# A change to a kernel

A Trainium2 kernel in raw Bass. Each change is traced through the code before it is run; then its result is given, and at the end why.

## The inputs

From the reference program:

~~~python
kernel_name = 'mk_sandwich_d1_jaxref_r8_51b853'
_drawn_inputs = setup_inputs
def setup_inputs(seed: int=0):
    np.random.seed(seed)
    _w = jnp.asarray
    def _L0_attn_setup():
        import jax, jax.numpy as jnp
        import numpy as np
        import math
        D_MODEL = 128
        NUM_HEADS = 16
        D_HEAD = D_MODEL // NUM_HEADS
        BATCH = 4
        SEQ = 256
        def _trunc_normal(key, shape, sd):
            return sd * jax.random.truncated_normal(key, -3.0, 3.0, shape, dtype=jnp.float32)
        key = jax.random.key(seed)
        kx, kq, kk, kv, ko = jax.random.split(key, 5)
        sd = (2.0 / (NUM_HEADS * D_HEAD + D_MODEL)) ** 0.5
        x = jax.random.normal(kx, (BATCH, SEQ, D_MODEL), dtype=jnp.float32)
        WQ = _trunc_normal(kq, (NUM_HEADS, D_HEAD, D_MODEL), sd)
        WK = _trunc_normal(kk, (NUM_HEADS, D_HEAD, D_MODEL), sd)
        WV = _trunc_normal(kv, (NUM_HEADS, D_HEAD, D_MODEL), sd)
        WO = _trunc_normal(ko, (NUM_HEADS, D_MODEL, D_HEAD), sd)
        return {'x': x, 'WQ': WQ, 'WK': WK, 'WV': WV, 'WO': WO}
    _L0_attn_in = _L0_attn_setup()
    def _L0_ffn_setup():
        import jax, jax.numpy as jnp
        import numpy as np
        E, D, F = (8, 128, 512)
        B, S = (4, 256)
        def _layernorm(x, g, b, eps=1e-05):
            mu = jnp.mean(x, axis=-1, keepdims=True)
            var = jnp.var(x, axis=-1, keepdims=True)
            return (x - mu) * jax.lax.rsqrt(var + eps) * g + b
        key = jax.random.key(seed)
        ks = jax.random.split(key, 5)
        return {'input_features': jax.random.normal(ks[0], (B, S, D), jnp.float32), 'centroids': jax.random.normal(ks[1], (E, D), jnp.float32) * 0.1, 'ln_g': jnp.ones((E, D), jnp.float32), 'ln_b': jnp.zeros((E, D), jnp.float32), 'w1': jax.random.normal(ks[2], (E, F, D), jnp.float32) * (1.0 / np.sqrt(D).astype(np.float32)), 'b1': jnp.zeros((E, F), jnp.float32), 'w2': jax.random.normal(ks[3], (E, D, F), jnp.float32) * (1.0 / np.sqrt(F).astype(np.float32)), 'b2': jnp.zeros((E, D), jnp.float32)}
    _L0_ffn_in = _L0_ffn_setup()
    _d = {'L0_attn_x': _L0_attn_in['x'], 'L0_attn_WQ': _L0_attn_in['WQ'], 'L0_attn_WK': _L0_attn_in['WK'], 'L0_attn_WV': _L0_attn_in['WV'], 'L0_attn_WO': _L0_attn_in['WO'], 'L0_ffn_centroids': _L0_ffn_in['centroids'], 'L0_ffn_ln_g': _L0_ffn_in['ln_g'], 'L0_ffn_ln_b': _L0_ffn_in['ln_b'], 'L0_ffn_w1': _L0_ffn_in['w1'], 'L0_ffn_b1': _L0_ffn_in['b1'], 'L0_ffn_w2': _L0_ffn_in['w2'], 'L0_ffn_b2': _L0_ffn_in['b2']}
    _x0 = _d['L0_attn_x']
    _d['L0_attn_x'] = jax.random.normal(jax.random.fold_in(jax.random.key(seed), 1), (16, 256, 128), dtype=_x0.dtype)
    del _x0
    return _d
def setup_inputs(seed=0):
    import zlib
    import numpy as np
    out = dict(_drawn_inputs(seed))
    spreads = {'L0_ffn_ln_g': (1.0, 0.2),
     'L0_ffn_ln_b': (0.0, 0.368),
     'L0_ffn_b1': (0.0, 0.375),
     'L0_ffn_b2': (0.0, 0.271)}
    factors = {}
    for name, (base, spread) in spreads.items():
        noise = np.random.default_rng([zlib.crc32(name.encode()), seed]).standard_normal(out[name].shape)
        drawn = base * np.exp(spread * noise) if base else spread * noise
        out[name] = jnp.asarray(drawn.astype(out[name].dtype))
    for name, factor in factors.items():
        out[name] = (out[name] * factor).astype(out[name].dtype)
    return out
~~~

## The kernel

This version passes the check below. Parts that the changes do not touch are left out, as marked.

~~~python
from contextlib import ExitStack
import numpy as np
import concourse.bass as bass
from concourse import mybir
ALU = mybir.AluOpType
ACT = mybir.ActivationFunctionType
AX_X = mybir.AxisListType.X
F32 = mybir.dt.float32
BF16 = mybir.dt.bfloat16
I32 = mybir.dt.int32
U32 = mybir.dt.uint32
P = 128
EPS = 1e-5
NEG = -1e30
class Nth:
    def __init__(self, k, trip=None, unroll=1):
        self.k, self.trip, self.unroll = k, trip, unroll
    def plus(self, n):
        return Nth(self.k + n, self.trip, self.unroll)
    def times(self, a, b=0):
        return a * self.k + b if self.trip is None else self.trip * (self.unroll * a) + (a * self.k + b)
# ... lines 22 to 29 left out
    def pick(self, table, width=1, step=1, b=0):
        at = self.times(step, b)
        if self.trip is None:
            return table[:, at:at + width]
        return table[:, bass.ds(at, width)]
def sandwich_kernel(nc, x, attn_w, w1t, w2t, ln_cols, b1_cols, b2, cent_t, out):
    B, SEQ, D = x.shape
    NH = 16
    DH = D // NH
    E, _, F = w1t.shape
    NT = B * SEQ // P
# ... lines 41 to 43 left out
    ST = NT + E - 1
    TOK, ALPHA, MEAN, VAR, RSTD, SHFT = range(2 * D, 2 * D + 6)
    ROW = 2 * D + 6
    CAP = (NT + 1) * P
    SP1 = F + 2 + FC
    assert D == P and SEQ == 2 * P and B % 2 == 0
    RING = 3
    UB, UT = 3, 8
# ... lines 52 to 56 left out
    with ExitStack() as ctx:
        def sb(name, shape, dt=F32):
            return ctx.enter_context(nc.sbuf_tensor(name, shape, dt))
# ... lines 60 to 67 left out
        cent = sb("cent", [P, E])
# ... lines 69 to 71 left out
        before = sb("before", [P, P])
        ones = sb("ones", [P, P])
        mhalf = sb("mhalf", [P, NT])
        x_all = sb("x_all", [P, NT, D])
# ... lines 76 to 78 left out
        mvx = sb("mvx", [P, NT, 2])
        vex = sb("vex", [P, NT])
        rsx = sb("rsx", [P, NT])
        stx = sb("stx", [P, NT, 6])
# ... lines 83 to 105 left out
        fT = sb("fT", [P, 2, P])
        aff = sb("aff", [P, NT, E])
        amax = sb("amax", [P, NT])
        eneg = sb("eneg", [P, NT])
        down = sb("down", [P, E])
        steps = sb("steps", [P, NT])
        slots = sb("slots", [P, ST])
        starts = sb("starts", [P, E])
        hotk = sb("hotk", [P, NT, E])
# ... lines 115 to 120 stand in the diff
        tokid = sb("tokid", [P, NT], I32)
        cnt = sb("cnt", [P, E])
        ends = sb("ends", [P, E], I32)
        above = sb("above", [P, E, NT])
        ntile = sb("ntile", [P, 4, E])
        over = sb("over", [P, 2, ST, E])
        skip = sb("skip", [P, E])
        esel = sb("esel", [P, ST])
# ... lines 129 to 131 left out
        def carve(table, *shapes):
            flat = table[:].rearrange("p a b c d -> p (a b c d)" if len(table.shape) == 5 else
                                      "p a b c -> p (a b c)" if len(table.shape) == 4 else "p a b -> p (a b)")
            at, views = 0, []
            for shape in shapes:
                n = int(np.prod(shape))
                view = flat[:, at:at + n]
# ... lines 139 to 142 left out
                views.append(view)
                at += n
# ... lines 145 to 151 left out
        ids = sb("ids", [P, 2], I32)
        nbz = sb("nbz", [P, 2])
        S = ps("S", [P, 2, 512])
        ST0 = ps("ST0", [P, 4, SEQ])
        ST1 = ps("ST1", [P, 4, P])
        O = ps("O", [P, 2, 2, SEQ])
        M = ps("M", [P, 512])
        names = ("w_attn w_cent w_ffn x_in x_rest qzero kone ids_r consts pmem vmem vones "
# ... lines 160 to 167 stand in the diff
        aug_in = [sem(f"aug_in{p}") for p in range(RING)]
        sh_w = [sem(f"sh_w{h}") for h in (0, 1)]
        sh_in = [sem(f"sh_in{h}") for h in (0, 1)]
        FIRST_SCAT = (UB + 1 - 2) % RING
        scat = [sem(f"scat{p}") for p in range(RING)]
        xs_in = [sem(f"xs_in{p}") for p in range(UT)]
        out_s = [sem(f"out_s{p}") for p in (0, 1)]
        STATS = [(0, 2 * RING), (2 * RING, 4 * RING), (4 * RING, NT // 2 + 2 * RING), (NT // 2 + 2 * RING, NT)]
        block = ctx.enter_context(nc.Block())
        LAST = B - 1
# ... lines 178 to 187 left out
        def iterations(eng, step):
            first = UB + 1
            trips = (B - 3 - first) // UB
            for i in range(first):
                step(Nth(i))
            with eng.Fori(0, trips) as trip:
                for k in range(UB):
                    step(Nth(first + k, trip, UB))
            for i in range(first + trips * UB, B + 4):
# ... lines 197 to 207 left out
        def tile(t, stage):
            n = t.plus(stage)
            return n if t.trip is not None or 0 <= n.k < ST else None
        def expert(eng, t):
            return eng.value_load(t.pick(eidx)[0:1], min_val=0, max_val=E - 1)
        def at(i, stage):
            b = i.plus(stage)
            return b if 0 <= b.k <= LAST else None
        @block.sync
        def _(sp):
# ... lines 218 to 220 left out
            sp.dma_start(x_all[:, 2 * RING:NT, :], xv[:, 2 * RING:NT, :]).then_inc(s["x_rest"], 16)
# ... lines 222 to 256 left out
            def step(i):
                if b := at(i, 0):
                    shift(b, 1)
                if b := at(i, 2):
                    parts_out(b)
                if b := at(i, 2):
                    parts_in(b)
                if b := at(i, 1):
                    shift(b, 0)
                if i.trip is None and i.k <= B:
                    e = i.k if i.k <= UB else i.k - (B + 1 - E)
# ... lines 268 to 270 left out
                if i.k == 0:
                    sp.dma_start(cent[:, :], cent_t).then_inc(s["w_cent"], 16)
# ... lines 273 to 277 left out
            sp.wait_ge(s["ends_d"], 1)
            for e in range(E):
                end = sp.value_load(ends[0:1, e:e + 1], min_val=e * CAP, max_val=(e + 1) * CAP - P)
                sp.dma_start(xs_dram[bass.ds(end, P), :], fill[:, :]).then_inc(s["pads"], 16)
            sp.wait_ge(s["rt"], 1)
            for p in range(RING):
                sp.wait_ge(scat[p], 32 * len(range(p, B, RING)) + 16 * (p == FIRST_SCAT))
            sp.wait_ge(s["pads"], 16 * E)
            def rows_in(t):
                q = t.slot(UT)
                row = sp.value_load(t.pick(rows_at)[0:1], min_val=0, max_val=E * CAP)
# ... lines 289 to 302 left out
        def _(pool):
# ... lines 304 to 318 left out
            g.memset(before[:, :], 1.0).then_inc(s["pmem"], 1)
            g.memset(ones[:, :], 1.0).then_inc(s["consts"], 1)
# ... lines 321 to 324 left out
            g.affine_select(out=before[:, :], in_=before[:, :], compare_op=ALU.is_gt, fill=0.0, base=0,
# ... lines 326 to 332 left out
            def select(i, gr):
                v = p0[:, gr % 2, :, 0:P]
                wait_fixed(pool, s["exp0"], i.times(NG, gr + 1))
                g.affine_select(out=v, in_=v, compare_op=ALU.is_ge, fill=0.0, base=0,
                                pattern=[[0, 4], [1, P]], channel_multiplier=-1).then_inc(s["sel0"], 1)
                wait_fixed(pool, s["exp1"], i.times(NG, gr + 1))
                v = p1[:, gr % 2]
                g.affine_select(out=v, in_=v, compare_op=ALU.is_ge, fill=0.0, base=0,
                                pattern=[[0, 4], [1, P]], channel_multiplier=-1).then_inc(s["sel1"], 1)
            def power(b, n):
                pool.wait_ge(s["ln_ve"], b.times(3, n + 1))
                dst = rs_ln[:, n] if n < 2 else pay[:, b.slot(RING), :, RSTD]
                g.tensor_tensor(dst, ve_ln[:, n], mhalf[:, 0:2], op=ALU.pow).then_inc(s["ln_rs"], 1)
            def number(b):
                wait_fixed(pool, s["x2_d"], b.times(1, 1))
                g.tensor_copy(pay[:, b.slot(RING), :, TOK].bitcast(I32), b.pick(tokid, 2, 2)).then_inc(s["id_in"], 1)
            def scatter(b, t):
                p = b.slot(RING)
                if t == 0:
                    wait_fixed(pool, s["ln_sh"], b.times(1, 1))
                    wait_fixed(pool, s["id_in"], b.times(1, 1))
                    wait_fixed(pool, s["al_d"], b.times(1, 1))
                    wait_fixed(pool, s["pos_d"], b.times(1, 1))
                g.indirect_dma_start(out=xs_dram, out_offset=bass.IndirectOffsetOnAxis(ap=pos[:, p, t:t + 1].bitcast(U32), axis=0),
                                     in_=pay[:, p, t, :], in_offset=None).then_inc(scat[p], 16)
# ... lines 358 to 362 left out
            g.iota(tokid[:, :], [[P, NT]], base=0, channel_multiplier=1).then_inc(s["ids_r"], 1)
            g.memset(fill[:, :], 0.0).then_inc(s["ids_r"], 1)
            g.iota(fill_at[:, :], [[0, 1]], base=E * CAP, channel_multiplier=1).then_inc(s["ids_r"], 1)
            for table, by, base in ((down, -1, E), (steps, P, 0), (slots, 1, 0), (starts, CAP, 0), (run[:, 0], CAP // P, 0)):
# ... lines 367 to 369 left out
            g.iota(fill[:, TOK:TOK + 1].bitcast(I32), [[0, 1]], base=NT * P, channel_multiplier=1).then_inc(s["ids_r"], 1)
            pool.wait_ge(s["ids_r"], 4)
            g.indirect_dma_start(out=xs_dram, out_offset=bass.IndirectOffsetOnAxis(ap=fill_at[:, 0:1].bitcast(U32), axis=0),
                                 in_=fill[:, :], in_offset=None).then_inc(scat[FIRST_SCAT], 16)
            low(Nth(2))
            def step(i):
                t, ln, last = at(i, 0), at(i, -2), at(i, -4)
                if t:
                    select(t, 0)
# ... lines 379 to 396 stand in the diff
                if b := at(i, 3):
                    low(b)
            iterations(pool, step)
            def leave(t):
                p = t.slot(2)
                wait_fixed(pool, s["zo_d"], t.times(1, 1))
                g.indirect_dma_start(out=out.rearrange("b t d -> (b t) d"),
                                     out_offset=bass.IndirectOffsetOnAxis(ap=ids[:, p:p + 1].bitcast(U32), axis=0),
                                     in_=zo[:, p, :], in_offset=None, bounds_check=NT * P - 1, oob_is_err=False)\
# ... lines 406 to 417 left out
        def _(act):
            a = nc.scalar
            def xnT_out(b):
                p = b.slot(RING)
                act.wait_ge(s["xnT_r"], b.times(1, 1))
                if b.follows(RING):
                    act.wait_ge(s["v_r"], b.times(1, 1 - RING))
                a.activation(xnT[:, p], M[:, 0:SEQ], ACT.Copy).then_inc(s["xnT_d"], 1)
            def high(b):
                p = b.slot(RING)
                act.wait_ge(s["qk_r"], b.times(1, 1))
                if b.follows(RING):
                    act.wait_ge(qk_w[p], b.turns(RING, 16))
                a.activation(part(p, 0), M[:, :].rearrange("p (s t) -> p s t", s=2), ACT.Copy).then_inc(s["hi_d"], 1)
            def middle(b):
                p = b.slot(RING)
                act.wait_ge(s["r1_d"], b.times(1, 1))
                a.activation(part(p, 1), res1[:, :, :], ACT.Copy).then_inc(s["mid_d"], 1)
            def shift_out(b, half):
# ... lines 437 to 440 left out
                a.activation(nmT[:, p, half], M[:, 0:P // 2].bitcast(BF16)[0:32, 0:P], ACT.Copy).then_inc(s["sh_d"], 1)
# ... lines 442 to 446 left out
            def v_out(b):
# ... lines 448 to 453 left out
                a.activation(vaug[:, p, :, :, 0:DH], M[:, 0:SEQ].rearrange("p (t h d) -> p t h d", t=2, d=DH),
                             ACT.Copy).then_inc(s["v_d"], 1)
# ... lines 456 to 463 left out
            def o_out(i, half):
# ... lines 465 to 467 left out
                a.activation(oT[:, 2 * half:2 * half + 2], O[:, half], ACT.Copy).then_inc(s["o_ev"], 1)
            def onT_out(i):
                act.wait_ge(s["onT_r"], i.times(1, 1))
                if i.follows(1):
                    act.wait_ge(s["y_r"], i.times(1))
                a.activation(onT[:, :], M[:, 0:SEQ], ACT.Copy).then_inc(s["onT_d"], 1)
            def y_out(i):
                act.wait_ge(s["y_r"], i.times(1, 1))
                if i.follows(RING):
                    act.wait_ge(s["yn_d"], i.times(1, 1 - RING))
                a.activation(yb[:, i.slot(RING)], M[:, 0:SEQ].rearrange("p (t d) -> p t d", t=2), ACT.Copy).then_inc(s["y_d"], 1)
# ... lines 479 to 489 stand in the diff
            for n in (0, 1):
                xnT_out(Nth(n))
                high(Nth(n))
                middle(Nth(n))
                if n == 0:
                    v_out(Nth(n))
            xnT_out(Nth(2))
            shift_out(Nth(0), 0)
# ... lines 498 to 526 stand in the diff
                    v_out(nxt)
                if t:
                    exp_near(t, 3)
                if old:
# ... lines 531 to 540 stand in the diff
                    middle(new)
            iterations(act, step)
            def normalise(t):
                q = t.slot(UT)
                act.wait_ge(xs_in[q], t.turns(UT, 16, 16))
                if t.follows(2):
                    act.wait_ge(s["xsT_r"], t.times(1, -1))
                a.activation(nh[:, t.slot(2)], xs[:, q, 0:D], ACT.Identity, scale=xs[:, q, RSTD:RSTD + 1],
# ... lines 549 to 556 left out
            def enter(t):
# ... lines 558 to 562 left out
                a.activation(nT[:, p], (M, ST1[:, 0])[p][:, 0:P], ACT.Identity, scale=w1s[:, p, F:F + 1],
# ... lines 564 to 583 left out
        def _(pe):
            mm = nc.tensor.matmul
            m_free = [[]]
            def take_m():
                for name, value in m_free[0]:
                    pe.wait_ge(s[name], value)
            def transpose_x(b):
                take_m()
                pe.wait_ge(s["xn_r"], b.times(1, 1))
                for t in (0, 1):
                    last = nc.tensor.transpose(M[:, t * P:(t + 1) * P], xn[:, b.slot(RING), t], ident[:, :])
                last.then_inc(s["xnT_r"], 1)
                m_free[0] = [("xnT_d", b.times(1, 1))]
            def project_qk(b):
                take_m()
                pe.wait_ge(s["xnT_d"], b.times(1, 1))
                for w in (0, 1):
                    last = mm(M[:, w * SEQ:(w + 1) * SEQ], wat[:, w], xnT[:, b.slot(RING)], start=True, stop=True)
                last.then_inc(s["qk_r"], 1)
                m_free[0] = [("hi_d", b.times(1, 1)), ("r1_d", b.times(1, 1))]
            def project_v(b):
                take_m()
                for t in (0, 1):
                    last = mm(M[:, t * P:(t + 1) * P], xnT[:, b.slot(RING), t * P:(t + 1) * P], wat[:, 2],
                              start=True, stop=True)
                last.then_inc(s["v_r"], 1)
                m_free[0] = [("v_d", b.times(1, 1))]
            def transpose_shift(b, half):
                take_m()
                pe.wait_ge(s["nm_d"], b.times(2, half + 1))
                nc.tensor.transpose(M[:, 0:P // 2].bitcast(BF16)[0:32, 0:P],
                                    nmp[:, b.slot(RING), half].rearrange("p c r -> p (c r)"), identb[:, :]).then_inc(s["shT_r"], 1)
                m_free[0] = [("sh_d", b.times(2, half + 1))]
            def scores_by_query(b, gr, u):
                p = b.slot(RING)
                n = 3 * gr + u
                if n == 0:
                    pe.wait_ge(aug_in[p], b.turns(RING, 96, 96))
                if b.k > 0 or n >= 2:
                    pe.wait_ge(s["red"], b.times(12, n - 1))
                bank = S[:, n % 2]
                q, k = qaug[0:SHIFT, p], kaug[0:SHIFT, p]
                if u == 0:
                    mm(bank, identb[:, :], causal[:, :, :], start=True, stop=False)
                    for j in range(4):
                        h = 4 * gr + j
                        last = mm(bank[:, j * P:(j + 1) * P], q[:, h, 0:P], k[:, h, 0:P], start=False, stop=(j == 3))
                else:
                    mm(bank.rearrange("p (j c n) -> p j c n", j=2, c=2)[:, :, 1], identb[:, :], causal[:, 0:2],
                       start=True, stop=False)
                    for j in range(2):
                        h = 4 * gr + 2 * (u - 1) + j
                        for kb in (0, 1):
                            last = mm(bank[:, j * SEQ + kb * P:j * SEQ + (kb + 1) * P], q[:, h, P:SEQ],
                                      k[:, h, kb * P:(kb + 1) * P], start=False, stop=(j == 1 and kb == 1))
                last.then_inc(s["s_r"], 1)
            def scores_near(i, gr):
# ... lines 641 to 645 left out
                for j in range(4):
                    h = 4 * gr + j
                    last = mm(ST0[:, j], kaug[:, p, h, 0:P], qaug[:, p, h], start=True, stop=True)
                last.then_inc(s["st0_r"], 1)
            def scores_far(i, gr):
# ... lines 651 to 653 left out
                for j in range(4):
                    h = 4 * gr + j
                    last = mm(ST1[:, j], kaug[:, p, h, P:SEQ], qaug[:, p, h, P:SEQ], start=True, stop=True)
                last.then_inc(s["st1_r"], 1)
            def weigh_values(i, gr):
# ... lines 659 to 664 left out
                for j in range(4):
                    mm(O[32 * j:32 * j + 32, gr // 2, gr % 2, :], vaug[:, p, 0, 4 * gr + j], p0[:, gr % 2, j],
                       start=True, stop=False)
                pe.wait_ge(s["sel1"], i.times(NG, gr + 1))
                for j in range(4):
                    last = mm(O[32 * j:32 * j + 32, gr // 2, gr % 2, P:SEQ], vaug[:, p, 1, 4 * gr + j], p1[:, gr % 2, j],
                              start=False, stop=True)
                last.then_inc(s["pv"], 1)
            def transpose_o(i, qb):
                take_m()
                pe.wait_ge(s["o_ev"], i.times(2, 2))
                for gr in range(NG):
                    last = nc.tensor.transpose(M[:, gr * P:(gr + 1) * P], oT[:, gr, qb * P:(qb + 1) * P], ident[:, :])
                last.then_inc(s["otr_r"], 1)
                m_free[0] = [("on_d", i.times(2, qb + 1))]
            def transpose_on(i):
                take_m()
                pe.wait_ge(s["on_d"], i.times(2, 2))
                for qb in (0, 1):
                    last = nc.tensor.transpose(M[:, qb * P:(qb + 1) * P], on[:, qb].rearrange("p h v -> p (h v)"), ident[:, :])
                last.then_inc(s["onT_r"], 1)
                m_free[0] = [("onT_d", i.times(1, 1))]
            def project_o(i):
                take_m()
                for qb in (0, 1):
                    last = mm(M[:, qb * P:(qb + 1) * P], onT[:, qb * P:(qb + 1) * P], wat[:, 3], start=True, stop=True)
                last.then_inc(s["y_r"], 1)
                m_free[0] = [("y_d", i.times(1, 1))]
            def transpose_f(i):
                take_m()
                pe.wait_ge(s["f_d"], i.times(1, 1))
                for t in (0, 1):
# ... lines 697 to 718 stand in the diff
                transpose_x(Nth(n))
                project_qk(Nth(n))
                if n == 0:
                    project_v(Nth(n))
            transpose_x(Nth(2))
            pe.wait_ge(s["consts"], 6)
            for gr in range(NG):
                for u in range(3):
                    scores_by_query(Nth(0), gr, u)
                if gr == 1:
                    transpose_shift(Nth(0), 0)
                if gr == 2:
# ... lines 731 to 739 stand in the diff
                        scores_near(t, gr)
                    if nxt:
                        scores_by_query(nxt, gr, 0)
                    if gr == 0 and t:
                        transpose_shift(t, 1)
                    if gr == 1 and old:
                        transpose_o(old, 0)
                    if gr == 2 and nxt:
                        transpose_shift(nxt, 0)
                    if gr == 3 and old:
                        transpose_on(old)
                    if t:
# ... lines 752 to 779 stand in the diff
            pe.wait_ge(s["rt"], 1)
            def enter(t):
                p = t.slot(2)
                pe.wait_ge(s["nh_d"], t.times(1, 1))
                if t.follows(2):
                    pe.wait_ge(s["nT_d"], t.times(1, -1))
                nc.tensor.transpose((M, ST1[:, 0])[p][:, 0:P], nh[:, p], ident[:, :]).then_inc(s["xsT_r"], 1)
            def up(t):
                p = t.slot(2)
                pe.wait_ge(s["nT_d"], t.times(1, 1))
                for c in range(FC):
                    if t.follows(2) and c % 2 == 0:
                        pe.wait_ge(s["hd_d" if c else "ha_d"], t.times(1, -1))
                    last = mm(hidden(p, c), w1s[:, p, c * P:(c + 1) * P], nT[:, p], start=True, stop=True)
                    if c % 2:
                        last.then_inc(s["h_r"], 1)
            def down_(t):
# ... lines 797 to 801 left out
                for c in range(FC):
                    if c == FC // 2:
                        pe.wait_ge(s["hd_d"], t.times(1, 1))
                    last = mm(O[:, p, 0, 0:D], hs[:, p, c], w2_tab[:, bass.ds(e * (FC * D) + c * D, D)],
# ... lines 806 to 816 left out
        def _(dve):
            v = nc.vector
            def x_stats(n, k=None):
# ... lines 820 to 822 left out
                for t in range(lo, hi):
                    ins = v.bn_stats(stx[:, t], x_all[:, t])
                    if t == STATS[n][1] - 1:
                        ins.then_inc(s["st_x"], 1)
# ... lines 827 to 841 left out
            def normalise_x(b):
# ... lines 843 to 845 left out
                for t in (0, 1):
                    src = b.pick(x_all, 1, 2, t).rearrange("p o d -> p (o d)")
                    last = v.tensor_scalar(xn[:, p, t], src, b.pick(mvx, 1, 2, t)[:, :, 0], b.pick(rsx, 1, 2, t),
                                           ALU.subtract, ALU.mult)
                last.then_inc(s["xn_r"], 1)
            def residue(b):
                dve.wait_ge(s["hi_d"], b.times(1, 1))
                if b.follows(1):
                    dve.wait_ge(s["parts_d"], b.times(1))
                v.tensor_tensor(res1[:, :, :], M[:, :].rearrange("p (s t) -> p s t", s=2), part(b.slot(RING), 0),
                                ALU.subtract).then_inc(s["r1_d"], 1)
# ... lines 857 to 866 left out
            def maxima_and_stats(i, b, gr, u):
                maxima(b, gr, u)
                if i.k < 2:
                    x_stats(i.k + 2, 3 * gr + u)
            def shift_parts(b, half):
                p = b.slot(RING)
                src = nmf[:, p, 8 * half:8 * half + 8].rearrange("p h q -> p (h q)")
                dve.wait_ge(s["red"], b.times(12, 6 * half + 6))
                if b.follows(RING):
                    dve.wait_ge(s["shT_r"], b.times(2, half + 1 - 2 * RING))
                v.tensor_copy(nmp[:, p, half, 0], src).then_inc(s["nm_hi"], 1)
                dve.wait_ge(s["nm_hi"], b.times(2, half + 1))
                v.tensor_tensor(nmp[:, p, half, 1], src, nmp[:, p, half, 0], ALU.subtract).then_inc(s["nm_d"], 1)
            def divide(i, qb):
                mo = M[:, :].rearrange("p (h n) -> p h n", n=32)
# ... lines 882 to 894 left out
            def ln_stats(b, n):
                wait_fixed(dve, s[("y_d", "x2_d", "f_d")[n]], b.times(1, 1))
                for t in (0, 1):
                    last = v.bn_stats(st_ln[:, n, t], ln_src(b, n)(t))
                last.then_inc(s["ln_st"], 1)
            def ln_aggregate(b, n):
                wait_fixed(dve, s["ln_st"], b.times(3, n + 1))
# ... lines 902 to 904 left out
                last.then_inc(s["ln_ag"], 1)
            def ln_variance(b, n):
                dve.wait_ge(s["ln_ag"], b.times(3, n + 1))
                var = mv_ln[:, n, :, 1] if n < 2 else pay[:, b.slot(RING), :, VAR]
                v.tensor_scalar_add(ve_ln[:, n], var, EPS).then_inc(s["ln_ve"], 1)
            def ln_apply(b, n, dst, done):
                dve.wait_ge(s["ln_rs"], b.times(3, n + 1))
                for t in (0, 1):
                    last = v.tensor_scalar(dst(t), ln_src(b, n)(t), mv_ln[:, n, t, 0:1], rs_ln[:, n, t:t + 1],
                                           ALU.subtract, ALU.mult)
                last.then_inc(s[done], 1)
            def add_y(b):
                dve.wait_ge(s["yn_d"], b.times(1, 1))
                p = b.slot(RING)
                if b.follows(RING) or p == FIRST_SCAT:
                    dve.wait_ge(scat[p], b.turns(RING, 32, 16 * (p == FIRST_SCAT)))
# ... lines 921 to 927 stand in the diff
                if n == 1:
                    for t in (0, 1):
                        last = v.scalar_tensor_tensor(
                            out=b.pick(hotk, 1, 2, t).rearrange("p o e -> p (o e)"),
                            in0=b.pick(aff, 1, 2, t).rearrange("p o e -> p (o e)"),
                            scalar=b.pick(amax, 1, 2, t), in1=down[:, :], op0=ALU.is_equal, op1=ALU.mult)
                if n == 2:
                    last = v.tensor_reduce(b.pick(key, 2, 2), b.pick(hotk, 2, 2), op=ALU.max, axis=AX_X)
                if n == 3:
                    last = v.tensor_tensor(b.pick(hot, 2, 2), down[:, :].unsqueeze(1).to_broadcast([P, 2, E]),
                                           b.pick(key, 2, 2).unsqueeze(2).to_broadcast([P, 2, E]), ALU.is_equal)
                last.then_inc(s["chosen"], 1)
            def count(b, t):
                if t == 0:
                    dve.wait_ge(s["chosen"], b.times(4, 4))
                if t or b.follows(1):
                    dve.wait_ge(s["run_d"], b.times(2, t))
                v.tensor_tensor(b.pick(run, 1, 2, t + 1), b.pick(run, 1, 2, t), b.pick(hot, 1, 2, t), ALU.add)\
                    .then_inc(s["run_d"], 1)
            def alphas(b, n):
                if n == 0:
                    dve.wait_ge(s["ex_d"], b.times(1, 1))
                    v.tensor_scalar_add(b.pick(eneg, 2, 2), b.pick(eneg, 2, 2), 1.0).then_inc(s["al_p"], 1)
                else:
                    wait_fixed(dve, s["al_p"], b.times(1, 1))
                    v.reciprocal(pay[:, b.slot(RING), :, ALPHA], b.pick(eneg, 2, 2)).then_inc(s["al_d"], 1)
            def ln_shift(b):
                row = pay[:, b.slot(RING)]
                dve.wait_ge(s["ln_rs"], b.times(3, 3))
                v.scalar_tensor_tensor(out=row[:, :, SHFT], in0=row[:, :, MEAN], scalar=-1.0, in1=row[:, :, RSTD],
# ... lines 958 to 965 stand in the diff
                    v.tensor_reduce(b.pick(posf, 2, 2), b.pick(posw, 2, 2), op=ALU.add, axis=AX_X).then_inc(s["pf_d"], 1)
                if n == 2:
                    wait_fixed(dve, s["pf_d"], b.times(1, 1))
                    v.tensor_copy(pos[:, b.slot(RING)], b.pick(posf, 2, 2)).then_inc(s["pos_d"], 1)
            dve.wait_ge(s["rs_x"], 1)
            normalise_x(Nth(0))
            normalise_x(Nth(1))
            v.memset(qaug[:, 1].bitcast(F32), 0.0).then_inc(s["qzero"], 1)
            residue(Nth(0))
            v.memset(qaug[:, 2].bitcast(F32), 0.0).then_inc(s["qzero"], 1)
            residue(Nth(1))
# ... lines 977 to 985 left out
            for gr in range(NG):
                for u in range(3):
                    maxima(Nth(0), gr, u)
                if gr % 2:
                    shift_parts(Nth(0), gr // 2)
                if gr == 2:
                    residue(Nth(2))
            dve.wait_ge(s["rs_x"], 2)
            def step(i):
                new, nxt, old = at(i, 3), at(i, 1), at(i, -1)
                l2, l3, l4 = at(i, -2), at(i, -3), at(i, -4)
                if i.k in (3, 6):
                    dve.wait_ge(s["rs_x"], 3 if i.k == 3 else 4)
                if new:
                    normalise_x(new)
                if nxt:
                    maxima_and_stats(i, nxt, 0, 0)
                if l2:
                    ln_stats(l2, 0)
                if nxt:
                    maxima_and_stats(i, nxt, 0, 1)
                if l4:
                    alphas(l4, 0)
                if l2:
                    ln_aggregate(l2, 0)
                if nxt:
                    maxima_and_stats(i, nxt, 0, 2)
                if l4:
# ... lines 1014 to 1031 stand in the diff
                    if l2.follows(1):
                        dve.wait_ge(s["x2_d"], l2.times(1))
                    ln_apply(l2, 0, lambda t: yn[:, t], "yn_d")
                if nxt:
                    maxima_and_stats(i, nxt, 1, 2)
                    shift_parts(nxt, 0)
                if l2:
                    add_y(l2)
                if nxt:
                    maxima_and_stats(i, nxt, 2, 0)
                if l2:
# ... lines 1043 to 1048 stand in the diff
                if l2:
# ... lines 1050 to 1085 stand in the diff
            chain = [0]
            def link(ins):
                chain[0] += 1
                ins.then_inc(s["tl"], 1)
                dve.wait_ge(s["tl"], chain[0])
            dve.wait_ge(s["total_r"], 1)
            v.tensor_copy(ends[:, :], M[:, 0:E]).then_inc(s["ends_d"], 1)
            link(v.tensor_tensor(cnt[:, :], M[:, 0:E], starts[:, :], ALU.subtract))
            link(v.tensor_tensor(above[:, :, :], cnt[:, :].unsqueeze(2).to_broadcast([P, E, NT]),
                                 steps[:, :].unsqueeze(1).to_broadcast([P, E, NT]), ALU.is_gt))
# ... lines 1096 to 1110 left out
            v.tensor_scalar(rows_at[:, :], rowf[:, 1], float(E * CAP), None, ALU.min).then_inc(s["rt"], 1)
            dve.wait_ge(s["rt"], 1)
# ... lines 1113 to 1189 left out
def kernel(L0_attn_x, L0_attn_WQ, L0_attn_WK, L0_attn_WV, L0_attn_WO, L0_ffn_centroids, L0_ffn_ln_g, L0_ffn_ln_b,
# ... lines 1191 to 1205 left out
    ins, args = {}, {}
    for name, value in arrays.items():
        value = np.ascontiguousarray(value)
        ins[f"in_{name}"] = value
        args[name] = nc.dram_tensor(f"in_{name}", value.shape, mybir.dt.from_np(value.dtype), kind="ExternalInput").ap()
    out = nc.dram_tensor("out_x", tuple(L0_attn_x.shape), F32, kind="ExternalOutput").ap()
    sandwich_kernel(nc, out=out, **args)
    return run_bass_kernel_spmd(nc, [ins], core_ids=[0]).results[0]["out_x"]
~~~

## The check

Each version is built for the chip and then run in the instruction-level simulator with its race detector on. The run must end, and the outputs must be finite and agree with the reference within bounds. A version can fail by a data race, a semaphore race, a deadlock, NaN or inf, wrong values, a read of memory that it has not written, or a refusal by the build. The simulator fills memory that was never written with NaN and refuses most reads of bytes that still belong to an earlier tile.

## Change 1, to the kernel above

~~~diff
--- before.py
+++ after.py
@@ -115,6 +115,7 @@
         key = sb("key", [P, NT])
         hot = sb("hot", [P, NT, E])
         run = sb("run", [P, NT + 1, E])
+        rank = sb("rank", [P, NT, E])
         posw = sb("posw", [P, NT, E])
         posf = sb("posf", [P, NT])
         pos = sb("pos", [P, RING, 2], I32)
@@ -160,8 +161,8 @@
                  "st_x agg_x ve_x rs_x xn_r xnT_r xnT_d qk_r hi_d r1_d mid_d parts_d "
                  "v_r v_d s_r red nm_hi nm_d shT_r sh_d st0_r st1_r exp0 exp1 sel0 sel1 pv o_ev "
                  "otr_r rden_d on_d onT_r onT_d y_r y_d "
-                 "ln_st ln_ag ln_ve ln_rs yn_d x2_d f_d fT_r fT_d aff_r aff_d id_in "
-                 "ln_sh chosen ex_d al_p al_d run_d rank_r pw_d pf_d pos_d total_r tl ends_d rt pads "
+                 "ln_st ln_ag ln_ve ln_rs yn_d x2_d f_d fT_r fT_d ar_r ar_d id_in "
+                 "ln_sh chosen ex_d al_p al_d run_d pw_d pf_d pos_d total_r tl ends_d rt pads "
                  "w1_d nh_d xsT_r nT_d h_r ha_d hd_d z_r zb_d zf_d st_z agg_z ve_z rs_z nb_z zn_d zo_d").split()
         s = {n: sem(n) for n in names}
         qk_w = [sem(f"qk_w{p}") for p in range(RING)]
@@ -379,18 +380,19 @@
                     select(t, 1)
                 if ln:
                     power(ln, 0)
-                if last:
-                    scatter(last, 0)
                 if t:
                     select(t, 2)
                 if ln:
                     power(ln, 1)
+                if t:
+                    select(t, 3)
+                if last:
+                    scatter(last, 0)
+                if ln:
+                    power(ln, 2)
                 if last:
                     scatter(last, 1)
-                if t:
-                    select(t, 3)
                 if ln:
-                    power(ln, 2)
                     number(ln)
                 if i.k < 2:
                     power_x(i.k + 2)
@@ -479,11 +481,15 @@
             def fT_out(i):
                 act.wait_ge(s["fT_r"], i.times(1, 1))
                 if i.follows(1):
-                    act.wait_ge(s["aff_r"], i.times(1))
+                    act.wait_ge(s["ar_r"], i.times(1))
                 a.activation(fT[:, :, :], M[:, 0:SEQ].rearrange("p (t n) -> p t n", t=2), ACT.Copy).then_inc(s["fT_d"], 1)
-            def aff_out(i):
-                act.wait_ge(s["aff_r"], i.times(1, 1))
-                a.activation(i.pick(aff, 2, 2), M[:, 0:2 * E].rearrange("p (t e) -> p t e", e=E), ACT.Copy).then_inc(s["aff_d"], 1)
+            def affinities_and_ranks_out(n, ln, last):
+                act.wait_ge(s["ar_r"], n.times(1, 1))
+                if ln:
+                    ins = a.activation(ln.pick(aff, 2, 2), M[:, 0:2 * E].rearrange("p (t e) -> p t e", e=E), ACT.Copy)
+                if last:
+                    ins = a.activation(last.pick(rank, 2, 2), M[:, 2 * E:4 * E].rearrange("p (t e) -> p t e", e=E), ACT.Copy)
+                ins.then_inc(s["ar_d"], 1)
             def exp_negative(i):
                 act.wait_ge(s["chosen"], i.times(4, 1))
                 a.activation(i.pick(eneg, 2, 2), i.pick(amax, 2, 2), ACT.Exp, scale=-1.0).then_inc(s["ex_d"], 1)
@@ -498,29 +504,27 @@
             high(Nth(2))
             middle(Nth(2))
             def step(i):
-                t, new, nxt, old, ln = at(i, 0), at(i, 3), at(i, 1), at(i, -1), at(i, -3)
+                t, new, nxt, old, ln, last = at(i, 0), at(i, 3), at(i, 1), at(i, -1), at(i, -3), at(i, -4)
                 if t:
                     exp_near(t, 0)
                     shift_out(t, 1)
                     exp_far(t, 0)
+                if ln:
+                    fT_out(ln)
                 if old:
                     o_out(old, 1)
-                if ln:
-                    fT_out(ln)
+                if new:
+                    xnT_out(new)
                 if t:
                     exp_near(t, 1)
-                if t:
                     exp_far(t, 1)
-                if ln:
-                    aff_out(ln)
-                if t:
                     exp_near(t, 2)
                 if nxt:
                     shift_out(nxt, 0)
                 if t:
                     exp_far(t, 2)
-                if new:
-                    xnT_out(new)
+                if ln or last:
+                    affinities_and_ranks_out(i.plus(-3), ln, last)
                 if t:
                     o_out(t, 0)
                 if nxt:
@@ -531,10 +535,10 @@
                     onT_out(old)
                 if t:
                     exp_far(t, 3)
+                if new:
+                    high(new)
                 if old:
                     y_out(old)
-                if new:
-                    high(new)
                 if ln:
                     exp_negative(ln)
                 if new:
@@ -697,22 +701,21 @@
                     last = nc.tensor.transpose(M[:, t * P:(t + 1) * P], pay[:, i.slot(RING), t, 0:D], ident[:, :])
                 last.then_inc(s["fT_r"], 1)
                 m_free[0] = [("fT_d", i.times(1, 1))]
-            def affinities(i):
+            def affinities_and_ranks(n, ln, last):
                 take_m()
-                pe.wait_ge(s["fT_d"], i.times(1, 1))
-                if i.k == 0:
-                    pe.wait_ge(s["w_cent"], 16)
-                for t in (0, 1):
-                    last = mm(M[:, t * E:(t + 1) * E], fT[:, t], cent[:, :], start=True, stop=True)
-                last.then_inc(s["aff_r"], 1)
-                m_free[0] = [("aff_d", i.times(1, 1))]
-            def ranks(i):
-                take_m()
-                pe.wait_ge(s["run_d"], i.times(2, 2))
-                rank = M[:, 0:2 * E].rearrange("p (t e) -> p t e", e=E)
-                mm(rank, before[:, :], i.pick(hot, 2, 2), start=True, stop=False)
-                mm(rank, ones[:, :], i.pick(run, 2, 2), start=False, stop=True).then_inc(s["rank_r"], 1)
-                m_free[0] = [("pw_d", i.times(1, 1))]
+                if ln:
+                    pe.wait_ge(s["fT_d"], ln.times(1, 1))
+                    if ln.k == 0:
+                        pe.wait_ge(s["w_cent"], 16)
+                    for t in (0, 1):
+                        ins = mm(M[:, t * E:(t + 1) * E], fT[:, t], cent[:, :], start=True, stop=True)
+                if last:
+                    pe.wait_ge(s["run_d"], last.times(2, 2))
+                    rank_m = M[:, 2 * E:4 * E].rearrange("p (t e) -> p t e", e=E)
+                    mm(rank_m, before[:, :], last.pick(hot, 2, 2), start=True, stop=False)
+                    ins = mm(rank_m, ones[:, :], last.pick(run, 2, 2), start=False, stop=True)
+                ins.then_inc(s["ar_r"], 1)
+                m_free[0] = [("ar_d", n.times(1, 1))]
             pe.wait_ge(s["consts"], 2)
             pe.wait_ge(s["w_attn"], 16)
             for n in (0, 1):
@@ -731,9 +734,7 @@
                     project_qk(Nth(2))
             def step(i):
                 t, new, nxt, old, ln, last = at(i, 0), at(i, 3), at(i, 1), at(i, -1), at(i, -3), at(i, -4)
-                if UB < i.k < B - 2:
-                    m_free[0] = [("hi_d", i.times(1, 3)), ("r1_d", i.times(1, 3))]
-                elif B - 2 <= i.k < B + 2:
+                if UB < i.k < B + 2:
                     m_free[0] = [("y_d", i.times(1, -1))]
                 for gr in range(NG):
                     if t:
@@ -752,28 +753,26 @@
                         scores_far(t, gr)
                     if nxt:
                         scores_by_query(nxt, gr, 1)
+                    if gr == 0 and ln:
+                        transpose_f(ln)
                     if gr == 0 and old:
                         weigh_values(old, 3)
                     if gr > 0 and t:
                         weigh_values(t, gr - 1)
-                    if gr == 0 and ln:
-                        transpose_f(ln)
                     if gr == 1 and old:
                         transpose_o(old, 1)
-                    if gr == 2 and new:
+                    if gr == 2 and (ln or last):
+                        affinities_and_ranks(i.plus(-3), ln, last)
+                    if gr == 3 and new:
+                        project_qk(new)
+                    if nxt:
+                        scores_by_query(nxt, gr, 2)
+                    if gr == 0 and new:
                         transpose_x(new)
+                    if gr == 2 and nxt:
+                        project_v(nxt)
                     if gr == 3 and old:
                         project_o(old)
-                    if nxt:
-                        scores_by_query(nxt, gr, 2)
-                    if gr == 0 and last:
-                        ranks(last)
-                    if gr == 1 and ln:
-                        affinities(ln)
-                    if gr == 2 and nxt:
-                        project_v(nxt)
-                    if gr == 3 and new:
-                        project_qk(new)
             iterations(pe, step)
             take_m()
             mm(M[:, 0:E], ones[:, :], run[:, NT], start=True, stop=True).then_inc(s["total_r"], 1)
@@ -921,7 +920,7 @@
                 v.tensor_tensor(pay[:, p, :, D:2 * D], b.pick(x_all, 2, 2), yn[:, :, :], ALU.add).then_inc(s["x2_d"], 1)
             def choose(b, n):
                 if n == 0:
-                    dve.wait_ge(s["aff_d"], b.times(1, 1))
+                    dve.wait_ge(s["ar_d"], b.times(1, 1))
                     v.tensor_reduce(b.pick(amax, 2, 2), b.pick(aff, 2, 2), op=ALU.max, axis=AX_X).then_inc(s["chosen"], 1)
                     return
                 dve.wait_ge(s["chosen"], b.times(4, n))
@@ -958,8 +957,8 @@
                                        op0=ALU.mult, op1=ALU.mult).then_inc(s["ln_sh"], 1)
             def place(b, n):
                 if n == 0:
-                    dve.wait_ge(s["rank_r"], b.times(1, 1))
-                    v.tensor_tensor(b.pick(posw, 2, 2), M[:, 0:2 * E].rearrange("p (t e) -> p t e", e=E), b.pick(hot, 2, 2),
+                    dve.wait_ge(s["ar_d"], b.times(1, 2))
+                    v.tensor_tensor(b.pick(posw, 2, 2), b.pick(rank, 2, 2), b.pick(hot, 2, 2),
                                     ALU.mult).then_inc(s["pw_d"], 1)
                 if n == 1:
                     dve.wait_ge(s["pw_d"], b.times(1, 1))
@@ -1014,18 +1013,12 @@
                     alphas(l4, 1)
                 if l2:
                     ln_variance(l2, 0)
-                if l4:
-                    place(l4, 0)
                 if nxt:
                     maxima_and_stats(i, nxt, 1, 0)
-                if l4:
-                    place(l4, 1)
                 if old:
                     divide(old, 0)
                 if nxt:
                     maxima_and_stats(i, nxt, 1, 1)
-                if l4:
-                    place(l4, 2)
                 if old:
                     divide(old, 1)
                 if l2:
@@ -1043,6 +1036,8 @@
                     ln_stats(l2, 1)
                 if nxt:
                     maxima_and_stats(i, nxt, 2, 1)
+                if l4:
+                    place(l4, 0)
                 if l3:
                     choose(l3, 0)
                     ln_shift(l3)
@@ -1050,36 +1045,38 @@
                     ln_aggregate(l2, 1)
                 if nxt:
                     maxima_and_stats(i, nxt, 2, 2)
+                if l4:
+                    place(l4, 1)
                 if l3:
                     choose(l3, 1)
                 if l2:
                     ln_variance(l2, 1)
                 if nxt:
                     maxima_and_stats(i, nxt, 3, 0)
+                if l4:
+                    place(l4, 2)
                 if l3:
                     choose(l3, 2)
                 if nxt:
                     maxima_and_stats(i, nxt, 3, 1)
+                if new:
+                    residue(new)
                 if l3:
                     choose(l3, 3)
                 if l2:
                     ln_apply(l2, 1, lambda t: pay[:, l2.slot(RING), t, 0:D], "f_d")
+                if nxt:
+                    maxima_and_stats(i, nxt, 3, 2)
+                    shift_parts(nxt, 1)
                 if l3:
                     count(l3, 0)
                 if l2:
                     ln_stats(l2, 2)
-                if nxt:
-                    maxima_and_stats(i, nxt, 3, 2)
                 if l3:
                     count(l3, 1)
                 if l2:
                     ln_aggregate(l2, 2)
-                if nxt:
-                    shift_parts(nxt, 1)
-                if l2:
                     ln_variance(l2, 2)
-                if new:
-                    residue(new)
                 if i.k < 2:
                     x_variance(i.k + 2)
             iterations(dve, step)
~~~

### Trace

**Step 1, the hunks in order.**
1. New SBUF tensor `rank` [P, NT, E].
2. `aff_r`, `aff_d` and `rank_r` give way to `ar_r` and `ar_d`.
3. Pool: `select(t, 3)` moves before both scatters; `power(ln, 2)` sits between the scatters.
4. ACT: `fT_out` waits on `ar_r`; `affinities_and_ranks_out` copies M[0:2E] to `aff` and M[2E:4E] to `rank`.
5. ACT step order: `fT_out` precedes `o_out(old, 1)`, `xnT_out(new)` moves up, and `high(new)` goes before `y_out(old)`.
6. PE: one function does affinities and ranks in bank M.
7. PE: one `m_free` override, `y_d`, for UB < i.k < B + 2.
8. PE step order changes for M users.
9. DVE: `choose` waits `ar_d`; `place` reads `rank`.
10. DVE: `place`, `residue(new)` and `shift_parts(nxt, 1)` move.

**Step 2, sizes and names.** B = 16, NT = 32, E = 8. `rank` costs 32·8·4 = 1024 bytes per partition; the total cannot be formed from the printed lines. Every printed user of the removed names is replaced: `fT_out`, `aff_out`, `choose`, `place`, both PE functions. Left-out lines are not guessed at.

**Step 3, counts of `ar_r` and `ar_d`.** Both rise once per step with `ln or last`, and n = i − 3.
- i = 3: ln = 0, last None, so the count becomes 1. `choose(l3=0, 0)` asks 1.
- i = 4: count 2. `place(l4=0, 0)` asks `b.times(1, 2)` = 2 and `choose(1)` asks 2.
- i = 10 (in the loop): n = 7, count 8. `place(6)` asks 8 and `choose(7)` asks 8.
- i = 19: ln None, last = 15, n = Nth(16), count 17. `place(15)` asks 17.

`fT_out(ln)` asks `ar_r` ≥ ln, which is step i − 1's count, so the old fT has been read. The counts agree.

**Step 4, does one increment cover two instructions?** With both parts present, only the rank copy carries `ins.then_inc(s["ar_d"], 1)`. ScalarE's queue is strict FIFO in the Trainium skill's PSUM page, and the aff copy stands just before on the same engine. The PE pair is likewise covered, since matmuls complete in program order. DVE's reads of `aff` and PE's reuse of M are therefore both behind the increment.

**Step 5, accumulation in M.** The affinities use `start=True, stop=True` at columns 0:8 and 8:16. The rank group then starts with `start=True` at 16:32, clearing the bank's bits but not its data, as the skill's PSUM page says. The second rank matmul with `start=False` finds its own columns' bits set and adds. Affinity columns receive nothing more, so the cleared bits do not matter. 16 + 16 columns fit in the 512-column bank.

**Step 6, order of M users.** PE in a middle step: shift(t,1), f(ln), x(new), o(old,0), o(old,1), shift(nxt,0), affinities and ranks, v(nxt), on(old), qk(new), project_o(old).
The evacuators are ACT `shift_out`, `fT_out`, `xnT_out`, DVE `divide` twice, ACT `shift_out`, ranks out, `v_out`, `onT_out`, `high`, DVE `residue`, ACT `y_out`. ACT's own order matches this. Each PE function calls `take_m()` and sets the matching `m_free`. After qk it holds `hi_d` and `r1_d`, so project_o waits for both readers.

**Step 7, the override.** At step i it asks `y_d` ≥ i − 1. Step i − 1 projected old = i − 2, giving i − 1. First loop step 4 asks 3 and tail step 13 asks 12. Step 17 asks 16, from `project_o(15)` at step 16. Step 18 is not overridden and keeps `ar_d` ≥ 15 from step 17, where n = 14. Steps 1 to 3 keep the true static state. `hi_d` and `r1_d` were already awaited by PE before project_o. No gap is found.

**Step 8, can high, residue and y_out cycle?** project_o waits `hi_d`, `r1_d`. `high(new)` now precedes `y_out(old)` on ACT; in the old order ACT would wait on `y_r` first and lock. `residue(new)` sits before `maxima(nxt,3,2)`, and `project_qk(new)` precedes `scores_by_query(nxt,3,2)`. That PE path needs `red` only up to `maxima(nxt,3,0)` and `select(t,2)`; neither is behind residue. `residue` also asks `parts_d` ≥ b, presumably counted by `low` for b − 1 in the previous Pool step (its body is left out); Pool's waits there on DVE are all on earlier DVE steps, and `select`'s are on ACT's `exp0` and `exp1`. It runs.

**Step 9, can the moved `place` block?** `place(l4,0)` needs `ar_d`, which needs PE's gr 2 slot after `weigh_values(t,1)`. PE reaches it with `scores_by_query(nxt,2,1)` (n = 7), asking `red` 6, that is maxima through (1,2). ACT reaches the copy after `exp_far(t,2)`, already fed. The rank part needs `run_d` ≥ 2·last + 2, from `count` in DVE's previous step. Then n = 10 asks `red` 9, maxima (2,2), which follows place but needs nothing later. No cycle.

**Step 10, Pool order.** `power(ln,1)` follows `select(t,2)` and needs `ln_variance(l2,1)`, before residue on DVE. `scatter(last,0)` needs `pos_d` from `place(l4,2)`, after maxima(3,0); `select(t,3)` is ahead of it, so the next step's `weigh_values(old,3)` is not held. `power(ln,2)` needs the end of that DVE step, and no wait of DVE in that step needs its result: `ln_shift(l3)` uses the previous step's. Good.

**Step 11, reused slots.** `pos` slot of b is rewritten at step b + 4, after `add_y(b)` at b + 2 awaited the scatters of b − 3. `pay` rows for ln and last have indices i − 2 and i − 4, different slots mod 3. `xnT_out(new)` asks `v_r` ≥ i + 1, met by `project_v` in step i − 1, so the slot is free. `posw` and `rank` are indexed per block and never reused in the loop.

**Step 12, first reads and end.** `transpose_x(new)` at gr 0 needs `normalise_x(new)`, first on DVE in that step. `ln_aggregate(l2,2)` and `ln_variance(l2,2)` are now neighbours, but `dve.wait_ge(s["ln_ag"], b.times(3, n + 1))` separates them. The closing total matmul takes `ar_d` ≥ 17, and `run_d` ≥ 32 was awaited at i = 19; `place` no longer reads M.

**Step 13, weighing.** No fault was found. The riskiest new access is DVE's read of `rank`, closed by `dve.wait_ge(s["ar_d"], b.times(1, 2))`; next is PE's reuse of M across the step edge, closed by the `y_d` override. The remaining doubt lies in left-out lines and the unsummed SBUF space. A pass is forecast.

Verdict before the run: it passes the check (chance of passing: 88 in 100).

### Result

The version passed the check.

## Why change 1 passed

A near version failed with a data race:

~~~text
PsumBankConflict: PSUM bank conflict (core 0): Activation READ(M) and the earlier PE WRITE(M) both use PSUM bank 7, partitions 0-31, and nothing orders them: the earlier instruction is PE instruction #741 and engine Activation is only synchronized with PE instructions through #739.
Prior Instruction I-3978 :  PE Matmult out=[dt.float32@M_set+16:[[512, 128], [1, 16]]] in=[dt.float32@run_set:R[PE_tmp_3976][[264, 128], [1, 16]], dt.float32@ones_set:[[128, 128], [1, 128]]] start_tensor_calc=False stop_tensor_calc=True tile_size=(128, 128) tile_position=(0, 0)  update:S[rank_r]++1
[cut]
~~~

From that version to this one (the hunks that bear on the fault; 5 others are left out):

~~~diff
--- before.py
+++ after.py
@@ -481,9 +482,13 @@
                 act.wait_ge(s["fT_r"], i.times(1, 1))
                 if i.follows(1):
-                    act.wait_ge(s["aff_r"], i.times(1))
+                    act.wait_ge(s["ar_r"], i.times(1))
                 a.activation(fT[:, :, :], M[:, 0:SEQ].rearrange("p (t n) -> p t n", t=2), ACT.Copy).then_inc(s["fT_d"], 1)
-            def aff_out(i):
-                act.wait_ge(s["aff_r"], i.times(1, 1))
-                a.activation(i.pick(aff, 2, 2), M[:, 0:2 * E].rearrange("p (t e) -> p t e", e=E), ACT.Copy).then_inc(s["aff_d"], 1)
+            def affinities_and_ranks_out(n, ln, last):
+                act.wait_ge(s["ar_r"], n.times(1, 1))
+                if ln:
+                    ins = a.activation(ln.pick(aff, 2, 2), M[:, 0:2 * E].rearrange("p (t e) -> p t e", e=E), ACT.Copy)
+                if last:
+                    ins = a.activation(last.pick(rank, 2, 2), M[:, 2 * E:4 * E].rearrange("p (t e) -> p t e", e=E), ACT.Copy)
+                ins.then_inc(s["ar_d"], 1)
             def exp_negative(i):
                 act.wait_ge(s["chosen"], i.times(4, 1))
@@ -519,6 +524,6 @@
                 if t:
                     exp_far(t, 2)
-                if ln:
-                    aff_out(ln)
+                if ln or last:
+                    affinities_and_ranks_out(i.plus(-3), ln, last)
                 if t:
                     o_out(t, 0)
@@ -697,21 +702,19 @@
                 last.then_inc(s["fT_r"], 1)
                 m_free[0] = [("fT_d", i.times(1, 1))]
-            def affinities_and_ranks(i, last):
+            def affinities_and_ranks(n, ln, last):
                 take_m()
-                m_free[0] = []
-                if i:
-                    pe.wait_ge(s["fT_d"], i.times(1, 1))
-                    if i.k == 0:
+                if ln:
+                    pe.wait_ge(s["fT_d"], ln.times(1, 1))
+                    if ln.k == 0:
                         pe.wait_ge(s["w_cent"], 16)
                     for t in (0, 1):
                         ins = mm(M[:, t * E:(t + 1) * E], fT[:, t], cent[:, :], start=True, stop=True)
-                    ins.then_inc(s["aff_r"], 1)
-                    m_free[0].append(("aff_d", i.times(1, 1)))
                 if last:
                     pe.wait_ge(s["run_d"], last.times(2, 2))
-                    rank = M[:, 2 * E:4 * E].rearrange("p (t e) -> p t e", e=E)
-                    mm(rank, before[:, :], last.pick(hot, 2, 2), start=True, stop=False)
-                    mm(rank, ones[:, :], last.pick(run, 2, 2), start=False, stop=True).then_inc(s["rank_r"], 1)
-                    m_free[0].append(("pw_d", last.times(1, 1)))
+                    rank_m = M[:, 2 * E:4 * E].rearrange("p (t e) -> p t e", e=E)
+                    mm(rank_m, before[:, :], last.pick(hot, 2, 2), start=True, stop=False)
+                    ins = mm(rank_m, ones[:, :], last.pick(run, 2, 2), start=False, stop=True)
+                ins.then_inc(s["ar_r"], 1)
+                m_free[0] = [("ar_d", n.times(1, 1))]
             pe.wait_ge(s["consts"], 2)
             pe.wait_ge(s["w_attn"], 16)
@@ -955,6 +958,6 @@
             def place(b, n):
                 if n == 0:
-                    dve.wait_ge(s["rank_r"], b.times(1, 1))
-                    v.tensor_tensor(b.pick(posw, 2, 2), M[:, 2 * E:4 * E].rearrange("p (t e) -> p t e", e=E), b.pick(hot, 2, 2),
+                    dve.wait_ge(s["ar_d"], b.times(1, 2))
+                    v.tensor_tensor(b.pick(posw, 2, 2), b.pick(rank, 2, 2), b.pick(hot, 2, 2),
                                     ALU.mult).then_inc(s["pw_d"], 1)
                 if n == 1:
~~~

The tightest place is bank M, where affinities and ranks now share one PE slot. In the near version the affinity pair raised `aff_r` before the rank matmuls were issued. ACT, waiting on `aff_r`, could then read M while PE still wrote columns 16 to 31. The message shows this: Activation READ(M) against the PE write at `M_set+16` that updates `rank_r`, with Activation synchronized only through PE #739 and the write being #741. Bank 7, partitions 0-31 are shared even though the columns differ. The rule is in the PSUM skill page (guard by bank × quadrant, not by address), and the message enforces it.

In this version `ins.then_inc(s["ar_r"], 1)` sits on the last matmul of whichever parts exist, so `act.wait_ge(s["ar_r"], n.times(1, 1))` orders ACT behind all of them. DVE no longer reads M there: ACT copies ranks to `rank`, and `place` waits `dve.wait_ge(s["ar_d"], b.times(1, 2))`. That also leaves one engine reading the bank; in the near version DVE waited on `rank_r` and read M with nothing printed ordering it against ACT's affinity read (likely a second conflict, not run). `m_free[0] = [("ar_d", n.times(1, 1))]` holds the next PE writer behind both copies.

The trace in hindsight. Steps 3 and 4 decided it: the counts 1, 2, 8 and 17 recount correctly, and one increment covers both parts. Step 4 did not name the bank conflict that an earlier increment would cause.

Step 7 stands in "`hi_d` and `r1_d` were already awaited by PE before project_o": while `new` exists, project_o's own `take_m()` awaits them; at steps 13 to 16 there is no project_qk, and the last one's readers were awaited at step 12.

Step 12's "`run_d` ≥ 32 was awaited at i = 19" is correct: 2·15 + 2 = 32.

Step 8 is false in "needs `red` only up to `maxima(nxt,3,0)`": the last such wait before `project_qk(new)` is that of `scores_by_query(nxt,3,1)`, n = 10, which asks 9, maxima through (2,2), as step 9 says. The wait for `maxima(nxt,3,0)` belongs to n = 11, after project_qk. The conclusion of no cycle is unchanged.

Step 8 guessed at `low`, step 6 at `divide`. The pass settles the space doubt and the simulator's view of those orders, not the chip's.

To carry over. When two matmul groups are merged into one PSUM bank and quadrant, check that each reader is ordered behind the last matmul of the merged set, or PE's later matmuls behind that reader, even where columns are disjoint, and that two reading engines are ordered.
